# Chunk-major order of the attention score/PV units, and a new interleaving of the two halves in the post-attention step chain

A Trainium2 kernel in raw Bass, reviewed for correctness before it was run.

## The reference

~~~python
import numpy as np
import jax
import jax.numpy as jnp
def _softmax(x, axis=-1):
    return jax.nn.softmax(x, axis=axis)
def _gelu(x):
    return jax.nn.gelu(x, approximate=True)
def _silu(x):
    return jax.nn.silu(x)
def _sigmoid(x):
    return jax.nn.sigmoid(x)
def _layernorm(x, axis=-1, eps=1e-05):
    m = jnp.mean(x, axis=axis, keepdims=True)
    v = jnp.var(x, axis=axis, keepdims=True)
    return (x - m) / jnp.sqrt(v + eps)
def _scatter_add(tgt, idx, src, axis=0):
    return tgt.at[idx].add(src)
def _segment_sum(src, seg, n):
    return jax.ops.segment_sum(src, seg, n)
kernel_name = 'mk_perceiver_d1_seqx_r4_d4aa80'
def setup_inputs(seed: int=0):
    np.random.seed(seed)
    _w = jnp.asarray
    def _rec_inputs():
        import jax
        import jax.numpy as jnp
        _rk = jax.random.key(seed)
        x = -0.0002928 + 1 * jax.random.normal(jax.random.fold_in(_rk, 1), (8, 64, 256), jnp.float32)
        _lenS = 64 - jax.random.randint(jax.random.fold_in(_rk, 7), (8,), 0, max(1, 64 // 4) + 1, jnp.int32)
        _lenS2 = 1601 - jax.random.randint(jax.random.fold_in(_rk, 8), (8,), 0, max(1, 1601 // 4) + 1, jnp.int32)
        _ctx_1024P = jax.random.normal(jax.random.fold_in(_rk, 11), (8, 16, 256), jnp.float32)
        _ctx_1024c = jax.random.dirichlet(jax.random.fold_in(_rk, 511), 0.3 * jnp.ones((16,), jnp.float32), (8, 1601))
        _ctx_1024t = jnp.einsum('bsk,bkd->bsd', _ctx_1024c, _ctx_1024P)
        _ctx_1024t = _ctx_1024t * jax.lax.rsqrt(jnp.mean(jnp.square(_ctx_1024t)) + 1e-12) * 0.953939
        ctx_1024 = -1.39393e-06 + 0.999914 * (_ctx_1024t + 0.3 * jax.random.normal(jax.random.fold_in(_rk, 611), (8, 1601, 256), jnp.float32))
        return (x, ctx_1024)
    x, ctx_1024 = _rec_inputs()
    def _L0_xattn_setup():
        import jax, jax.numpy as jnp
        import numpy as np
        import math
        EPS = 1e-05
        def _layernorm(x, gamma, beta):
            mu = jnp.mean(x, axis=-1, keepdims=True)
            var = jnp.mean(jnp.square(x - mu), axis=-1, keepdims=True)
            return (x - mu) * jax.lax.rsqrt(var + EPS) * gamma + beta
        key = jax.random.key(seed)
        ks = jax.random.split(key, 8)
        B, Sq, Sk, D = (2, 512, 512, 256)
        s = 1.0 / math.sqrt(D)
        return {'Q': jax.random.normal(ks[0], (B, Sq, D), jnp.float32), 'K': jax.random.normal(ks[1], (B, Sk, D), jnp.float32), 'Wq': jax.random.normal(ks[2], (D, D), jnp.float32) * s, 'bq': jnp.zeros((D,), jnp.float32), 'Wk': jax.random.normal(ks[3], (D, D), jnp.float32) * s, 'bk': jnp.zeros((D,), jnp.float32), 'Wv': jax.random.normal(ks[4], (D, D), jnp.float32) * s, 'bv': jnp.zeros((D,), jnp.float32), 'Wo': jax.random.normal(ks[5], (D, D), jnp.float32) * s, 'bo': jnp.zeros((D,), jnp.float32), 'g0': jnp.ones((D,), jnp.float32), 'b0': jnp.zeros((D,), jnp.float32), 'g1': jnp.ones((D,), jnp.float32), 'b1': jnp.zeros((D,), jnp.float32)}
    _L0_xattn_all = _L0_xattn_setup()
    _L0_xattn_in = {k: v for k, v in _L0_xattn_all.items() if k in ('Wq', 'bq', 'Wk', 'bk', 'Wv', 'bv', 'Wo', 'bo', 'g0', 'b0', 'g1', 'b1')}
    del _L0_xattn_all
    def _L0_attn_setup():
        import jax, jax.numpy as jnp
        import numpy as np
        N_EMBD = 256
        QK_DIM = 16
        key = jax.random.key(seed)
        k1, k2, k3, k4, k5 = jax.random.split(key, 5)
        b, s = (8, 512)
        lim = 1.0 / np.sqrt(N_EMBD)
        return {'x': jax.random.normal(k1, (b, s, N_EMBD), dtype=jnp.float32), 'w_q': jax.random.uniform(k2, (QK_DIM, N_EMBD), minval=-lim, maxval=lim, dtype=jnp.float32), 'b_q': jax.random.uniform(k3, (QK_DIM,), minval=-lim, maxval=lim, dtype=jnp.float32), 'w_k': jax.random.uniform(k4, (QK_DIM, N_EMBD), minval=-lim, maxval=lim, dtype=jnp.float32), 'b_k': jax.random.uniform(k5, (QK_DIM,), minval=-lim, maxval=lim, dtype=jnp.float32)}
    _L0_attn_all = _L0_attn_setup()
    _L0_attn_in = {k: v for k, v in _L0_attn_all.items() if k in ('w_q', 'b_q', 'w_k', 'b_k')}
    del _L0_attn_all
    def _L0_ffn_setup():
        import jax, jax.numpy as jnp
        import numpy as np
        B, S, D, F, E = (4, 512, 256, 1024, 8)
        key = jax.random.key(seed)
        ks = jax.random.split(key, 7)
        s1 = 1.0 / np.sqrt(D)
        s2 = 1.0 / np.sqrt(F)
        x = jax.random.normal(ks[0], (B, S, D), dtype=jnp.float32)
        W1 = jax.random.uniform(ks[1], (E, D, F), jnp.float32, -s1, s1)
        b1 = jax.random.uniform(ks[2], (E, F), jnp.float32, -s1, s1)
        W2 = jax.random.uniform(ks[3], (E, F, D), jnp.float32, -s2, s2)
        b2 = jax.random.uniform(ks[4], (E, D), jnp.float32, -s2, s2)
        Wr = jax.random.uniform(ks[5], (D, E), jnp.float32, -s1, s1)
        br = jax.random.uniform(ks[6], (E,), jnp.float32, -s1, s1)
        return {'x': x, 'W1': W1, 'b1': b1, 'W2': W2, 'b2': b2, 'Wr': Wr, 'br': br}
    _L0_ffn_all = _L0_ffn_setup()
    _L0_ffn_in = {k: v for k, v in _L0_ffn_all.items() if k in ('W1', 'b1', 'W2', 'b2', 'Wr', 'br')}
    del _L0_ffn_all
    return {'x': x, 'ctx_1024': ctx_1024, 'L0_xattn_Wq': _L0_xattn_in['Wq'], 'L0_xattn_bq': _L0_xattn_in['bq'], 'L0_xattn_Wk': _L0_xattn_in['Wk'], 'L0_xattn_bk': _L0_xattn_in['bk'], 'L0_xattn_Wv': _L0_xattn_in['Wv'], 'L0_xattn_bv': _L0_xattn_in['bv'], 'L0_xattn_Wo': _L0_xattn_in['Wo'], 'L0_xattn_bo': _L0_xattn_in['bo'], 'L0_xattn_g0': _L0_xattn_in['g0'], 'L0_xattn_b0': _L0_xattn_in['b0'], 'L0_xattn_g1': _L0_xattn_in['g1'], 'L0_xattn_b1': _L0_xattn_in['b1'], 'L0_attn_w_q': _L0_attn_in['w_q'], 'L0_attn_b_q': _L0_attn_in['b_q'], 'L0_attn_w_k': _L0_attn_in['w_k'], 'L0_attn_b_k': _L0_attn_in['b_k'], 'L0_ffn_W1': _L0_ffn_in['W1'], 'L0_ffn_b1': _L0_ffn_in['b1'], 'L0_ffn_W2': _L0_ffn_in['W2'], 'L0_ffn_b2': _L0_ffn_in['b2'], 'L0_ffn_Wr': _L0_ffn_in['Wr'], 'L0_ffn_br': _L0_ffn_in['br']}
def reference(x, ctx_1024, L0_xattn_Wq, L0_xattn_bq, L0_xattn_Wk, L0_xattn_bk, L0_xattn_Wv, L0_xattn_bv, L0_xattn_Wo, L0_xattn_bo, L0_xattn_g0, L0_xattn_b0, L0_xattn_g1, L0_xattn_b1, L0_attn_w_q, L0_attn_b_q, L0_attn_w_k, L0_attn_b_k, L0_ffn_W1, L0_ffn_b1, L0_ffn_W2, L0_ffn_b2, L0_ffn_Wr, L0_ffn_br):
    import jax
    import jax.numpy as jnp
    def _L0_xattn_ref(Q, K, Wq, bq, Wk, bk, Wv, bv, Wo, bo, g0, b0, g1, b1):
        import jax, jax.numpy as jnp
        import numpy as np
        import math
        EPS = 1e-05
        def _layernorm(x, gamma, beta):
            mu = jnp.mean(x, axis=-1, keepdims=True)
            var = jnp.mean(jnp.square(x - mu), axis=-1, keepdims=True)
            return (x - mu) * jax.lax.rsqrt(var + EPS) * gamma + beta
        H = 16
        B, Sq, D = Q.shape
        dh = D // H
        Qp = Q @ Wq + bq
        Kp = K @ Wk + bk
        Vp = Kp @ Wv + bv
        Qh = Qp.reshape(B, Sq, H, dh).transpose(0, 2, 1, 3)
        Kh = Kp.reshape(B, -1, H, dh).transpose(0, 2, 1, 3)
        Vh = Vp.reshape(B, -1, H, dh).transpose(0, 2, 1, 3)
        scores = jnp.einsum('bhqd,bhkd->bhqk', Qh, Kh) / math.sqrt(dh)
        attn = jax.nn.softmax(scores, axis=-1)
        Oh = Qh + jnp.einsum('bhqk,bhkd->bhqd', attn, Vh)
        O = Oh.transpose(0, 2, 1, 3).reshape(B, Sq, D)
        O = _layernorm(O, g0, b0)
        O = O + jax.nn.gelu(O @ Wo + bo, approximate=False)
        O = _layernorm(O, g1, b1)
        return O
    def _L0_attn_ref(x, w_q, b_q, w_k, b_k):
        import jax, jax.numpy as jnp
        import numpy as np
        N_EMBD = 256
        QK_DIM = 16
        s = x.shape[-2]
        q = jnp.einsum('bsd,ed->bse', x, w_q) + b_q
        k = jnp.einsum('bsd,ed->bse', x, w_k) + b_k
        scale = 1.0 / jnp.sqrt(jnp.asarray(QK_DIM, dtype=x.dtype))
        mask = jnp.arange(s)[:, None] >= jnp.arange(s)[None, :]
        scores = jnp.einsum('bqe,bke->bqk', q, k) * scale
        scores = jnp.where(mask[None], scores, jnp.asarray(-10000.0, dtype=x.dtype))
        probs = jax.nn.softmax(scores, axis=-1)
        return jnp.einsum('bqk,bkv->bqv', probs, x)
    def _L0_ffn_ref(x, W1, b1, W2, b2, Wr, br):
        import jax, jax.numpy as jnp
        import numpy as np
        B, S, D, F, E = (4, 512, 256, 1024, 8)
        b, s, d = x.shape
        e = Wr.shape[1]
        logits = x @ Wr + br
        idx = jnp.argmax(logits, axis=-1)
        probs = jax.nn.softmax(logits, axis=-1)
        gates = jnp.take_along_axis(probs, idx[..., None], axis=-1)[..., 0]
        xf = x.reshape(-1, d)
        idxf = idx.reshape(-1)
        gf = gates.reshape(-1)
        out = jnp.zeros_like(xf)
        for ei in range(e):
            h = jax.nn.gelu(xf @ W1[ei] + b1[ei], approximate=False)
            y = h @ W2[ei] + b2[ei]
            mask = (idxf == ei).astype(xf.dtype)
            out = out + y * (gf * mask)[:, None]
        return out.reshape(b, s, d)
    x = x + _L0_xattn_ref(_layernorm(x, axis=-1), ctx_1024, L0_xattn_Wq, L0_xattn_bq, L0_xattn_Wk, L0_xattn_bk, L0_xattn_Wv, L0_xattn_bv, L0_xattn_Wo, L0_xattn_bo, L0_xattn_g0, L0_xattn_b0, L0_xattn_g1, L0_xattn_b1)
    x = x + _L0_attn_ref(_layernorm(x, axis=-1), L0_attn_w_q, L0_attn_b_q, L0_attn_w_k, L0_attn_b_k)
    x = x + _L0_ffn_ref(_layernorm(x, axis=-1), L0_ffn_W1, L0_ffn_b1, L0_ffn_W2, L0_ffn_b2, L0_ffn_Wr, L0_ffn_br)
    return x
_drawn_inputs = setup_inputs
def setup_inputs(seed=0):
    import zlib
    import numpy as np
    out = dict(_drawn_inputs(seed))
    spreads = {'L0_xattn_bq': (0.0, 0.1),
     'L0_xattn_bk': (0.0, 0.1),
     'L0_xattn_bv': (0.0, 0.1),
     'L0_xattn_bo': (0.0, 0.1),
     'L0_xattn_g0': (1.0, 0.2),
     'L0_xattn_b0': (0.0, 0.1),
     'L0_xattn_g1': (1.0, 0.2),
     'L0_xattn_b1': (0.0, 0.1)}
    factors = {'L0_attn_b_q': 8.0,
     'L0_attn_b_k': 64.0,
     'L0_ffn_b1': 26.882,
     'L0_ffn_b2': 8.0,
     'L0_ffn_br': 8.0}
    for name, (base, spread) in spreads.items():
        noise = np.random.default_rng([zlib.crc32(name.encode()), seed]).standard_normal(out[name].shape)
        drawn = base * np.exp(spread * noise) if base else spread * noise
        out[name] = jnp.asarray(drawn.astype(out[name].dtype))
    for name, factor in factors.items():
        out[name] = (out[name] * factor).astype(out[name].dtype)
    return out
~~~

## The kernel before

This version passed the check below.

Parts that the change does not touch are left out, as marked.

~~~python
from contextlib import ExitStack
import concourse.bass as bass
from concourse import mybir
F32 = mybir.dt.float32
BF16 = mybir.dt.bfloat16
ALU = mybir.AluOpType
ACT = mybir.ActivationFunctionType
AX = mybir.AxisListType
ET = mybir.EngineType
EPS = 1e-5
def perceiver_kernel(nc, x, ctx_in, Wq, bq, Wk, bk, Wv, bv, Wo, bo, g0, b0, g1, b1,
                     w_q, b_q, w_k, b_k, W1, fb1, W2, fb2, Wr, br, out):
    NB, SQ, D = x.shape
    SK = ctx_in.shape[1]
    H, DH = 16, D // 16
    P = 128
    KD = D // P
    NT = NB * SQ // P
    T = NB * SQ
    KT = -(-SK // P)
    KL = SK - (KT - 1) * P
    CH = 4
    NC = -(-KT // CH)
    HG = H // 2
    NPJ = HG // 2
    FC = NC - 1
    UG = NPJ * FC + 1
    UB = 2 * UG
    NV = -(-KT // 2)
    NTR = KD * NC
    NKP = 2 * NC
    QR = 6 * DH
    KR = QR + 3
    VW = DH + 1
    RP = 4
    assert KT == FC * CH + 1 and NPJ * P <= 512
    RR = 4
    E_, F_ = W1.shape[0], W1.shape[2]
    FT = F_ // P
    QD = w_q.shape[0]
    NS = NT + E_ - 1
    assert NS % 2 == 1
    def width(c):
        return min(CH * P, SK - c * CH * P)
    def keys(t):
        return min(P, SK - t * P)
    def unit(u):
        if u < UG - 1:
            j, c = divmod(u, FC)
            return [(j, c * CH + t, t) for t in range(CH)]
        return [(j, KT - 1, j) for j in range(NPJ)]
    def ring_free(n, b, first):
        if n >= RP:
            return b * UB + n - RP + 1
        if first:
            return None
        return (b - 1) * UB + max(m for m in range(UB) if m % RP == n) + 1
    ctx = ExitStack()
    with ctx:
        def sb(name, shape, dt=F32):
            return ctx.enter_context(nc.sbuf_tensor(name, shape, dt))
        def sem(name):
            return ctx.enter_context(nc.semaphore(name))
        bank = [ctx.enter_context(nc.psum_tensor(f"bank{n}", [P, 512], F32)) for n in range(8)]
        bkT = [bank[0], bank[1]]
        bkV = [bank[2], bank[1]]
        bkX = [bank[3], bank[4]]
        bkS = [bank[5], bank[6]]
        bkK = [bank[5], bank[6], bank[3], bank[4]]
        bkH = [bank[2], bank[3], bank[6], bank[7]]
        bkO = bank[7]
        q_scr = nc.dram_tensor("q_parts", [3, D, T], BF16, kind="Internal").ap()
        k_scr = nc.dram_tensor("k_parts", [3, D, SK], BF16, kind="Internal").ap()
        x_scr = nc.dram_tensor("x_slots", [NS * P, D], F32, kind="Internal").ap()
        a_scr = nc.dram_tensor("a_slots", [NS * P, D + 2], F32, kind="Internal").ap()
        ident = sb("ident", [P, P])
        identb = sb("identb", [P, P], BF16)
        wq_sb = sb("wq_sb", [P, KD, D])
        wk_sb = sb("wk_sb", [P, KD, D])
        wv_sb = sb("wv_sb", [P, KD, D])
        wo_sb = sb("wo_sb", [P, KD, D])
        wkv = sb("wkv", [P, KD, D])
        bqc = sb("bqc", [P, KD])
        bqs = sb("bqs", [P, KD])
        bkc = sb("bkc", [P, KD])
        rows = sb("rows", [P, 7, D])
        bkv = sb("bkv", [P, D])
        x_sb = sb("x_sb", [P, NT, D])
        xn = sb("xn", [P, NT, D])
        xnT = sb("xnT", [P, KD, T])
        qtok = sb("qtok", [P, NT, D])
        st = sb("st", [P, NT, 6])
        mv = sb("mv", [P, NT, 2])
        rstd = sb("rstd", [P, NT])
        ve = sb("ve", [P, NT])
        nwt = sb("nwt", [P, NT])
        half = sb("half", [P, NT])
        oall = sb("oall", [SQ, NB, D])
        wqk = sb("wqk", [QD, 2, D])
        wqkT = sb("wqkT", [P, 2, KD, QD])
        bqk = sb("bqk", [QD, 2])
        wr_sb = sb("wr_sb", [P, KD, E_])
        br_row = sb("br_row", [P, E_])
        b1_rows = sb("b1_rows", [E_ * FT, P])
        b1c = sb("b1c", [P, E_ * FT])
        b2_sb = sb("b2_sb", [E_, D])
        iota = sb("iota", [P, NS])
        iota8 = iota[:, 0:E_]
        before = sb("before", [P, P])
        all1 = sb("all1", [P, P])
        lower = sb("lower", [P, E_, E_])
        empty = sb("empty", [P, D + 2])
        number = sb("number", [P, NT], mybir.dt.int32)
        most = sb("most", [P, SQ])
        least = sb("least", [P, SQ])
        attn = ExitStack()
        def ab(name, shape, dt=F32):
            return attn.enter_context(nc.sbuf_tensor(name, shape, dt))
        cx = ab("cx", [P, KT, D])
        cxT = ab("cxT", [P, KD, SK])
        kp = [ab(f"kp{n}", [P, KD, SK], BF16) for n in range(3)]
        res = ab("res", [P, RR, CH * P])
        kst = ab("kst", [KR, H, SK], BF16)
        qst = ab("qst", [QR, H, T], BF16)
        qb = ab("qb", [KR, H, SQ], BF16)
        vaug = ab("vaug", [P, KT, H, VW])
        osb = ab("osb", [P, H // 4 * P])
        setup = ExitStack()
        def setup_sb(name, shape, dt=F32):
            return setup.enter_context(nc.sbuf_tensor(name, shape, dt))
        wkT = setup_sb("wkT", [P, KD, D])
        qf = setup_sb("qf", [P, KD, T])
        qp = [setup_sb(f"qp{n}", [P, KD, T], BF16) for n in range(3)]
        setup.close()
        prob = ab("prob", [P, RP, CH * P])
        mx = ab("mx", [P, H // 2, NC])
        nm = ab("nm", [P, NPJ])
        nr = ab("nr", [P, NPJ])
        mpt = ab("mpt", [P, NPJ, 4], BF16)
        rec = ab("rec", [P, H // 4, 2])
        attn.close()
        o_sb = sb("o_sb", [P, NT, D])
        u_sb = sb("u_sb", [P, NT, D])
        q2T = sb("q2T", [QD, T])
        k2T = sb("k2T", [QD, T])
        sc = sb("sc", [P, NT, SQ])
        s4 = sb("s4", [P, NT])
        r4 = sb("r4", [P, NT])
        pblk = sb("pblk", [P, NT, P])
        pT = sb("pT", [P, NT, P])
        lg = sb("lg", [P, NT, E_])
        ex = sb("ex", [P, NT, E_])
        gates = sb("gates", [P, NT, E_])
        gT = sb("gT", [E_, T])
        extra = sb("extra", [P, NT, D + 2])
        chosen = sb("chosen", [P, NT, E_])
        earlier = sb("earlier", [P, NT + 1, E_])
        ntiles = sb("ntiles", [P, E_])
        scan = sb("scan", [P, E_, E_])
        base = sb("base", [P, E_])
        rank = sb("rank", [P, NT, E_])
        slot_f = sb("slot_f", [P, NT])
        slot = sb("slot", [P, NT], mybir.dt.uint32)
        past = sb("past", [P, NS, E_])
        expert_f = sb("expert_f", [P, NS])
        expert = sb("expert", [P, NS], mybir.dt.int32)
        w1_sb = [sb(f"w1_sb{n}", [P, KD, F_]) for n in range(2)]
        w2_sb = [sb(f"w2_sb{n}", [P, FT, D]) for n in range(2)]
        xg = sb("xg", [P, 2, D])
        xgT = sb("xgT", [P, KD, P])
        h_sb = sb("h_sb", [P, F_])
        hT = sb("hT", [P, FT, P])
        eg = sb("eg", [P, 2, D + 2])
        id_u = sb("id_u", [P, 2, 1], mybir.dt.uint32)
        y_sb = sb("y_sb", [P, 2, D])
        s_const = sem("s_const")
        s_ones = sem("s_ones")
        s_kones = sem("s_kones")
        l_x = sem("l_x")
        l_wk = sem("l_wk")
        l_w = sem("l_w")
        l_rows = sem("l_rows")
        s_chain = sem("s_chain")
        s_var = sem("s_var")
        s_pow = sem("s_pow")
        s_half = sem("s_half")
        s_xn = sem("s_xn")
        s_xtr = sem("s_xtr")
        s_xT = sem("s_xT")
        s_wtr = sem("s_wtr")
        s_wT = sem("s_wT")
        s_wkvp = sem("s_wkvp")
        s_wkv = sem("s_wkv")
        s_bqs = sem("s_bqs")
        s_qps = sem("s_qps")
        s_qf = sem("s_qf")
        s_qtp = sem("s_qtp")
        s_qt = sem("s_qt")
        s_qparts = sem("s_qparts")
        l_qw = sem("l_qw")
        l_qst = sem("l_qst")
        l_ctx = [sem(f"l_ctx{c}") for c in range(NC)]
        s_tr = sem("s_tr")
        s_ctxT = [sem(f"s_ctxT{k}") for k in range(KD)]
        s_kproj = sem("s_kproj")
        s_k1 = sem("s_k1")
        s_res = sem("s_res")
        s_k2 = sem("s_k2")
        s_k3 = sem("s_k3")
        l_kw = [sem(f"l_kw{g}") for g in range(2)]
        l_kst = [sem(f"l_kst{g}") for g in range(2)]
        s_qb = sem("s_qb")
        s_v = sem("s_v")
        s_vev = sem("s_vev")
        s_ms = sem("s_ms")
        s_mx = sem("s_mx")
        s_mp = sem("s_mp")
        s_mstep = sem("s_mstep")
        s_rec = sem("s_rec")
        s_mtr = sem("s_mtr")
        s_mrow = sem("s_mrow")
        s_st = sem("s_st")
        s_exp = sem("s_exp")
        s_pv = sem("s_pv")
        s_ocp = sem("s_ocp")
        s_otr = sem("s_otr")
        s_oev = sem("s_oev")
        l_xa = [sem(f"l_xa{h}") for h in range(2)]
        l_small = sem("l_small")
        s_iota = sem("s_iota")
        s_pz = sem("s_pz")
        s_xb = sem("s_xb")
        s_smallT = sem("s_smallT")
        s_smallc = sem("s_smallc")
        s_o1 = sem("s_o1")
        s_wo = sem("s_wo")
        s_gelu = sem("s_gelu")
        s_nT = sem("s_nT")
        s_nTc = sem("s_nTc")
        s_xn2 = sem("s_xn2")
        s_qk = sem("s_qk")
        s_qkc = sem("s_qkc")
        s_sc = sem("s_sc")
        s_sub = sem("s_sub")
        s_sexp = sem("s_sexp")
        s_pblk = sem("s_pblk")
        s_pT = sem("s_pT")
        s_pTc = sem("s_pTc")
        s_att = sem("s_att")
        s_xn3 = sem("s_xn3")
        s_lg = sem("s_lg")
        s_lsub = sem("s_lsub")
        s_lexp = sem("s_lexp")
        s_gate = sem("s_gate")
        s_gT = sem("s_gT")
        s_gTc = sem("s_gTc")
        s_b2 = sem("s_b2")
        l_w1 = [sem(f"l_w1_{n}") for n in range(2)]
        l_w2 = [sem(f"l_w2_{n}") for n in range(2)]
        s_zero = sem("s_zero")
        s_route = sem("s_route")
        l_zero = sem("l_zero")
        s_chosen = sem("s_chosen")
        s_rank = sem("s_rank")
        s_slot = sem("s_slot")
        s_expert = sem("s_expert")
        l_slots = sem("l_slots")
        l_xg = [sem(f"l_xg{n}") for n in range(2)]
        s_xg = sem("s_xg")
        s_xgT = sem("s_xgT")
        s_h = sem("s_h")
        s_hc = sem("s_hc")
        s_ht = sem("s_ht")
        s_gelu2 = sem("s_gelu2")
        s_y = sem("s_y")
        s_yc = sem("s_yc")
        s_acc = sem("s_acc")
        l_extra = sem("l_extra")
        l_eg = [sem(f"l_eg{n}") for n in range(2)]
        l_out = [sem(f"l_out{n}") for n in range(2)]
        chain = [0]
        norms = [0]
        transposed = [0]
        turned = [0]
        turned_at = {}
        def link(dve, ins):
            chain[0] += 1
            ins.then_inc(s_chain, 1)
            dve.wait_ge(s_chain, chain[0])
        def norm_stats(dve, src, tiles):
            for t in tiles:
                ins = dve.bn_stats(st[:, t, :], src[:, t, :])
            link(dve, ins)
            for t in tiles:
                ins = dve.bn_aggr(mv[:, t, :], st[:, t, :])
            link(dve, ins)
            dve.tensor_scalar(ve[:, tiles[0]:tiles[-1] + 1], mv[:, tiles[0]:tiles[-1] + 1, 1], EPS, None, ALU.add
                              ).then_inc(s_var, 1)
        def norm_factor(dve, tiles):
            at = slice(tiles[0], tiles[-1] + 1)
            norms[0] += 1
            dve.wait_ge(s_pow, norms[0])
            link(dve, dve.scalar_tensor_tensor(out=nwt[:, at], in0=rstd[:, at], scalar=-0.5, in1=rstd[:, at],
                                               op0=ALU.mult, op1=ALU.mult))
            link(dve, dve.tensor_tensor(nwt[:, at], nwt[:, at], ve[:, at], ALU.mult))
            link(dve, dve.scalar_tensor_tensor(out=rstd[:, at], in0=nwt[:, at], scalar=1.5, in1=rstd[:, at],
                                               op0=ALU.add, op1=ALU.mult))
        def norm_apply(dve, dst, src, tiles, done):
            for t in tiles:
                dve.tensor_scalar(dst[:, t, :], src[:, t, :], mv[:, t, 0:1], rstd[:, t:t + 1],
                                  ALU.subtract, ALU.mult).then_inc(done, 1)
        def norm_apply_gain(dve, dst, src, tiles, gain, added):
            for t in tiles:
                ins = dve.scalar_tensor_tensor(out=u_sb[:, t, :], in0=src[:, t, :], scalar=mv[:, t, 0:1],
                                               in1=rows[:, gain, :], op0=ALU.subtract, op1=ALU.mult)
            link(dve, ins)
            for t in tiles:
                ins = dve.scalar_tensor_tensor(out=dst[:, t, :], in0=u_sb[:, t, :], scalar=rstd[:, t:t + 1],
                                               in1=added(t), op0=ALU.mult, op1=ALU.add)
            return ins
        def pool_pow(pool, n, tiles):
            at = slice(tiles[0], tiles[-1] + 1)
            pool.wait_ge(s_var, n)
            pool.tensor_tensor(rstd[:, at], ve[:, at], half[:, at], ALU.pow).then_inc(s_pow, 1)
        def tiles_of(h):
            return list(range(h * NT // 2, (h + 1) * NT // 2))
        CHAIN_EARLY = {1: "a0", 4: "a1", 6: "a2", 8: "a3"}
        CHAIN = [("g", 0), ("b0", 0), ("a0", 1), ("b1", 0), ("a1", 1), ("b2", 0), ("a2", 1), ("c0", 0), ("a3", 1),
                 ("c1", 0), ("g", 1), ("c2", 0), ("c3", 0), ("b0", 1), ("c4", 0), ("b1", 1), ("c5", 0), ("c6", 0),
                 ("b2", 1), ("d0", 0), ("c0", 1), ("d1", 0), ("c1", 1), ("d2", 0), ("c2", 1), ("d3", 0), ("c3", 1),
                 ("c4", 1), ("c5", 1), ("c6", 1), ("d0", 1), ("d1", 1), ("d2", 1), ("d3", 1)]
        def over_tiles(eng_type, step):
            step(0, 0, True)
            with nc.Fori(0, (NS - 3) // 2, engines=(eng_type,)) as i:
                step(2 * i + 1, 1, True)
                step(2 * i + 2, 0, True)
            step(NS - 2, 1, False)
            step(NS - 1, 0, False)
        def tail_loads(sp):
            sp.wait_ge(s_v, NB * NV)
            for g in range(2):
                sp.wait_ge(l_kw[g], NB * 48)
            for h in range(2):
                sp.wait_ge(s_oev, (h + 1) * NB // 2)
                for odd in range(2):
                    sp.dma_start(o_sb[odd * SQ:(odd + 1) * SQ, tiles_of(h)[0]:tiles_of(h)[-1] + 1, :],
                                 oall[:, h * NB // 2 + odd:(h + 1) * NB // 2:2, :]).then_inc(l_xa[h], 16)
            sp.wait_ge(s_zero, 2)
            sp.dma_start(x_scr.rearrange("(s p) d -> p s d", p=P),
                         empty[:, 0:D].unsqueeze(1).broadcast_to([P, NS, D])).then_inc(l_zero, 16)
            sp.dma_start(a_scr.rearrange("(s p) d -> p s d", p=P),
                         empty[:, :].unsqueeze(1).broadcast_to([P, NS, D + 2])).then_inc(l_zero, 16)
            def load_w1(e, ring):
                sp.dma_start(w1_sb[ring][:, :, :], W1[e].rearrange("a (k p) f -> p (a k) f", p=P)
                             ).then_inc(l_w1[ring], 16)
            def load_w2(e, ring):
                sp.dma_start(w2_sb[ring][:, :, :], W2[e].rearrange("a (f p) d -> p (a f) d", p=P)
                             ).then_inc(l_w2[ring], 16)
            def expert_of(tile):
                return bass.ds(sp.value_load(expert[0:1, bass.ds(tile, 1)], min_val=0, max_val=E_ - 1), 1)
            load_w1(slice(0, 1), 0)
            load_w2(slice(0, 1), 0)
            sp.wait_ge(s_expert, 1)
            e = expert_of(1)
            sp.wait_ge(l_slots, NT * 16)
            for s in range(2):
                sp.dma_start(xg[:, s, :], x_scr[s * P:(s + 1) * P, :]).then_inc(l_xg[s], 16)
            load_w1(e, 1)
            load_w2(e, 1)
            sp.wait_ge(l_extra, NT * 16)
            for s in range(2):
                sp.dma_start(eg[:, s, :], a_scr[s * P:(s + 1) * P, :]).then_inc(l_eg[s], 16)
            def step(s, ring, more):
                if more:
                    e = expert_of(s + 2)
                    sp.wait_ge(s_xg, s + 1)
                    sp.dma_start(xg[:, ring, :], x_scr[bass.ds((s + 2) * P, P), :]).then_inc(l_xg[ring], 16)
                    sp.wait_ge(s_h, 2 * s + 2)
                    load_w1(e, ring)
                if more:
                    sp.wait_ge(s_y, s + 1)
                    load_w2(e, ring)
                    sp.wait_ge(s_yc, s + 1)
                    sp.dma_start(eg[:, ring, :], a_scr[bass.ds((s + 2) * P, P), :]).then_inc(l_eg[ring], 16)
            over_tiles(ET.SP, step)
            for ring in range(2):
                sp.wait_ge(l_out[ring], (NS + 1 - ring) // 2 * 16)
        def tail_pool(pool):
            pool.wait_ge(l_rows, 16 * 7)
            pool.wait_ge(s_xn, NT)
            pool.tensor_tensor(x_sb[:, :, :], x_sb[:, :, :], rows[:, 6:7, :].broadcast_to([P, NT, D]), ALU.add
                               ).then_inc(s_xb, 1)
            pool.memset(most[:, :], 3e38).then_inc(s_route, 1)
            pool.memset(least[:, :], -3e38).then_inc(s_route, 1)
            pool.memset(empty[:, 0:D + 1], 0.0).then_inc(s_zero, 1)
            pool.memset(empty[:, D + 1:D + 2], float(T)).then_inc(s_zero, 1)
            for n in range(NS):
                pool.memset(iota[:, n:n + 1], float(n)).then_inc(s_iota, 1)
            pool.iota(number[:, :], pattern=[[P, NT]], base=0, channel_multiplier=1).then_inc(s_iota, 1)
            pool.memset(all1[:, :], 1.0).then_inc(s_route, 1)
            pool.memset(before[:, :], 1.0).then_inc(s_route, 1)
            pool.memset(lower[:, :, :], 1.0).then_inc(s_route, 1)
            pool.wait_ge(s_route, 5)
            pool.affine_select(out=before[:, :], in_=before[:, :], compare_op=ALU.is_gt, fill=0.0, base=0,
                               pattern=[[1, P]], channel_multiplier=-1).then_inc(s_route, 1)
            pool.affine_select(out=lower[:, :, :], in_=lower[:, :, :], compare_op=ALU.is_gt, fill=0.0, base=0,
                               pattern=[[1, E_], [-1, E_]], channel_multiplier=0).then_inc(s_route, 1)
            n = 7
            for odd in range(2):
                r = slice(odd * SQ, (odd + 1) * SQ)
                for m in (most, least):
                    pool.wait_ge(s_route, n)
                    pool.affine_select(out=m[r, :], in_=m[r, :], compare_op=ALU.is_ge, fill=-10000.0, base=0,
                                       pattern=[[-1, SQ]], channel_multiplier=1).then_inc(s_route, 1)
                    n += 1
            pool.wait_ge(s_route, n)
            pool.wait_ge(s_v, NB * NV)
            pool.memset(pblk[:, :, :], 0.0).then_inc(s_pz, 1)
            powers = [1]
            for step, h in [(step, 0) for step in CHAIN_EARLY.values()] + CHAIN:
                if step in ("a0", "b0", "b1", "c6"):
                    powers[0] += 1
                    pool_pow(pool, powers[0], tiles_of(h))
            pool.wait_ge(l_zero, 32)
            pool.wait_ge(s_xn3, NT)
            pool.wait_ge(s_slot, 1)
            for t in range(NT):
                pool.indirect_dma_start(x_scr[:, :], bass.IndirectOffsetOnAxis(ap=slot[:, t:t + 1], axis=0),
                                        xn[:, t, :], None).then_inc(l_slots, 16)
            pool.wait_ge(s_acc, 1)
            for t in range(NT):
                pool.indirect_dma_start(a_scr[:, :], bass.IndirectOffsetOnAxis(ap=slot[:, t:t + 1], axis=0),
                                        extra[:, t, :], None).then_inc(l_extra, 16)
            for s in range(NS):
                ring = s % 2
                pool.wait_ge(s_yc, s + 1)
                pool.indirect_dma_start(out.rearrange("b s d -> (b s) d"),
                                        bass.IndirectOffsetOnAxis(ap=id_u[:, ring, :], axis=0),
                                        y_sb[:, ring, :], None, bounds_check=T - 1, oob_is_err=False
                                        ).then_inc(l_out[ring], 16)
        def half_cols(h):
            return slice(h * T // 2, (h + 1) * T // 2)
        def chain_act(act, step, h):
            bX, bY = bank[1 + 2 * h], bank[2 + 2 * h]
            tt = slice(tiles_of(h)[0], tiles_of(h)[-1] + 1)
            if step in ("a2", "c0", "d1"):
                transposed[0] += 1
                act.wait_ge(s_nT, transposed[0])
                act.activation(xnT[:, :, half_cols(h)],
                               (bY if step == "d1" else bX)[:, :].rearrange("p (k t) -> p k t", k=KD), ACT.Copy
                               ).then_inc(s_nTc, 1)
            elif step == "g":
                act.wait_ge(s_wo, h + 1)
                act.activation(o_sb[:, tt, :], bY[:, :].rearrange("p (t d) -> p t d", d=D), ACT.Gelu
                               ).then_inc(s_gelu, 1)
            elif step == "c1":
                act.wait_ge(s_qk, h + 1)
                for a, dst in enumerate((q2T, k2T)):
                    act.activation(dst[:, half_cols(h)], bY[0:QD, a * T // 2:(a + 1) * T // 2], ACT.Identity,
                                   bias=bqk[:, a:a + 1]).then_inc(s_qkc, 1)
            elif step == "c3":
                act.wait_ge(s_sub, h + 1)
                act.activation(sc[:, tt, :], sc[:, tt, :], ACT.Exp).then_inc(s_sexp, 1)
            elif step == "c5":
                act.wait_ge(s_pT, h + 1)
                act.activation(pT[:, tt, :], bY[:, 0:T // 2].rearrange("p (t k) -> p t k", k=P), ACT.Copy
                               ).then_inc(s_pTc, 1)
            elif step == "d3":
                act.wait_ge(s_lsub, h + 1)
                act.activation(ex[:, tt, :], lg[:, tt, :], ACT.Exp).then_inc(s_lexp, 1)
        def tail_act(act):
            for step, h in CHAIN:
                chain_act(act, step, h)
            act.wait_ge(s_gT, 1)
            act.activation(gT[:, :], bank[4][0:E_, :], ACT.Copy).then_inc(s_gTc, 1)
            act.wait_ge(s_expert, 1)
            def step(s, ring, more):
                e = act.value_load(expert[0:1, bass.ds(s, 1)], min_val=0, max_val=E_ - 1)
                for f in range(FT):
                    if f % 2 == 0:
                        act.wait_ge(s_ht, s * FT // 2 + f // 2 + 1)
                    act.activation(hT[:, f, :], bkH[f // 2][:, f % 2 * P:(f % 2 + 1) * P], ACT.Gelu,
                                   bias=b1c[:, bass.ds(e * FT + f, 1)]).then_inc(s_gelu2, 1)
            over_tiles(ET.Activation, step)
        def chain_pe(pe, step, h):
            bX, bY = bank[1 + 2 * h], bank[2 + 2 * h]
            if step in ("a2", "c0", "d1"):
                pe.wait_ge(*{"a2": (s_o1, h + 1), "c0": (s_xn2, (h + 1) * NT // 2), "d1": (s_xn3, (h + 1) * NT // 2)}[step])
                for k in range(KD):
                    for n, t in enumerate(tiles_of(h)):
# ... lines 491 to 494 left out
                turned_at[step, h] = turned[0]
            elif step == "a3":
                pe.wait_ge(s_nTc, turned_at["a2", h])
                for n, t in enumerate(tiles_of(h)):
                    for k in range(KD):
# ... lines 500 to 503 left out
                mm.then_inc(s_wo, 1)
            elif step == "c1":
                pe.wait_ge(s_nTc, turned_at["c0", h])
                for a in range(2):
                    for k in range(KD):
                        mm = pe.matmul(bY[0:QD, a * T // 2:(a + 1) * T // 2], wqkT[:, a, k, :], xnT[:, k, half_cols(h)],
                                       start=(a == 0 and k == 0), stop=(k == KD - 1), skip_group_check=True)
                mm.then_inc(s_qk, 1)
            elif step == "c2":
                pe.wait_ge(s_qkc, 2 * h + 2)
                for n, t in enumerate(tiles_of(h)):
# ... lines 515 to 518 left out
                mm.then_inc(s_sc, 1)
            elif step == "c5":
                pe.wait_ge(s_pblk, h + 1)
                for n, t in enumerate(tiles_of(h)):
                    mm = pe.transpose(bY[:, n * P:(n + 1) * P], pblk[:, t, :], ident[:, :])
                mm.then_inc(s_pT, 1)
            elif step == "c6":
                pe.wait_ge(s_pTc, h + 1)
                for n, t in enumerate(tiles_of(h)):
# ... lines 528 to 536 left out
        def tail_pe(pe):
            for step, h in CHAIN:
                chain_pe(pe, step, h)
            pe.wait_ge(s_chosen, 1)
# ... lines 541 to 596 left out
        def chain_dve(dve, step, h):
# ... lines 598 to 600 left out
            n = len(tiles)
            if step == "a0":
                dve.wait_ge(l_xa[h], 32)
                link(dve, dve.tensor_tensor(o_sb[:, tt, :], o_sb[:, tt, :], qtok[:, tt, :], ALU.add))
                norm_stats(dve, o_sb, tiles)
            elif step == "a1":
                norm_factor(dve, tiles)
                norm_apply_gain(dve, xn, o_sb, tiles, 3, lambda t: rows[:, 4, :]).then_inc(s_o1, 1)
            elif step == "b0":
                dve.wait_ge(s_gelu, h + 1)
                dve.wait_ge(s_o1, h + 1)
                link(dve, dve.tensor_tensor(o_sb[:, tt, :], o_sb[:, tt, :], xn[:, tt, :], ALU.add))
                norm_stats(dve, o_sb, tiles)
            elif step == "b1":
                norm_factor(dve, tiles)
                dve.wait_ge(s_xb, 1)
                link(dve, norm_apply_gain(dve, x_sb, o_sb, tiles, 5, lambda t: x_sb[:, t, :]))
                norm_stats(dve, x_sb, tiles)
            elif step == "b2":
                norm_factor(dve, tiles)
                norm_apply(dve, xn, x_sb, tiles, s_xn2)
            elif step == "c3":
                dve.wait_ge(s_sc, h + 1)
                dve.wait_ge(s_route, 11)
# ... lines 625 to 631 left out
                dve.tensor_tensor(sc[:, tt, :], sc[:, tt, :], s4[:, tt].unsqueeze(2).broadcast_to(wide),
                                  ALU.subtract).then_inc(s_sub, 1)
            elif step == "c4":
                dve.wait_ge(s_sexp, h + 1)
                link(dve, dve.tensor_reduce(s4[:, tt], sc[:, tt, :], AX.X, ALU.add))
# ... lines 637 to 642 left out
                ins.then_inc(s_pblk, 1)
            elif step == "c6":
                dve.wait_ge(s_att, h + 1)
                link(dve, dve.tensor_tensor(x_sb[:, tt, :], bX[:, :].rearrange("p (t d) -> p t d", d=D),
# ... lines 647 to 675 left out
        def tail_dve(dve):
            for step, h in CHAIN:
                chain_dve(dve, step, h)
            wide = [P, NT, E_]
# ... lines 680 to 766 left out
        TAIL_ORDER = []
# ... lines 768 to 777 left out
        def _(sp):
# ... lines 779 to 784 left out
            sp.dma_start(bqc[:, :], bq.rearrange("(k p) -> p k", p=P), allow_slow_non_contiguous=True).then_inc(l_w, 16)
            for n, vec in enumerate((bq, bv, bo, g0, b0, g1, b1)):
                sp.dma_start(rows[:, n, :], vec.rearrange("(a n) -> a n", a=1).broadcast_to([P, D])
                             ).then_inc(l_rows, 16)
# ... lines 789 to 831 left out
        def _(pool):
# ... lines 833 to 844 left out
            def body(i, first):
                if not first:
                    pool.wait_ge(s_qb, i)
                for k in range(NKP):
                    g, c = divmod(k, NC)
                    pool.wait_ge(s_k2, i * NKP + k + 1)
                    if not first and c == 0:
# ... lines 852 to 868 left out
        def _(act):
# ... lines 870 to 881 left out
            def body(i, first, order, more):
                for kind, n in order:
                    if kind == "chain":
                        chain_act(act, n, 0)
                    if kind == "t":
                        c, kt = divmod(n, KD)
                        act.wait_ge(s_tr, i * NTR + n + 1)
                        if kt == 1:
# ... lines 890 to 897 left out
                    elif kind == "k":
                        g, c = divmod(n, NC)
                        act.wait_ge(s_kproj, i * NKP + n + 1)
                        if c == 0 and not first:
# ... lines 902 to 962 left out
        def _(pe):
            pe.wait_ge(s_const, 4)
            def body(i, first, order):
                for kind, n in order:
                    if kind == "chain":
                        chain_pe(pe, n, 0)
                    if kind == "t":
                        c, kt = divmod(n, KD)
                        if kt == 0:
                            pe.wait_ge(l_ctx[c], i * 16 + 16)
# ... lines 973 to 984 left out
                    elif kind == "k":
                        g, c = divmod(n, NC)
                        if not g:
                            for k in range(KD):
# ... lines 989 to 1016 left out
                    elif kind == "b":
                        g, u = divmod(n, UG)
                        if u == 0:
                            pe.wait_ge(l_kst[g], i * 96 + 96)
# ... lines 1021 to 1025 left out
                        if u < UG - 1:
                            j, c = divmod(u, FC)
                            parts = [(j, c * CH * P, CH * P, 0)]
                        else:
                            parts = [(j, (KT - 1) * P, KL, j * KL) for j in range(NPJ)]
                        for j, key, w, at in parts:
                            for e in range(2):
# ... lines 1033 to 1036 left out
                    elif kind == "m":
# ... lines 1038 to 1042 left out
                        else:
                            pe.wait_ge(s_mrow, 2 * i + 1)
                        for j in range(NPJ):
                            mm = pe.transpose(bank[0][:, 0:HG * SQ // 2].bitcast(BF16)[0:3, j * P:(j + 1) * P],
                                              mpt[:, j, 0:3], identb[:, :])
                        mm.then_inc(s_mtr, 1)
                    elif kind == "s":
                        b = i if n < UG else i - 1
                        g, u = divmod(n, UG)
                        if u == 0:
                            pe.wait_ge(s_mrow, 2 * b + g + 1)
# ... lines 1054 to 1067 left out
                    elif kind == "a":
                        b = i if n < UG else i - 1
                        g, u = divmod(n, UG)
                        if n == 0:
                            pe.wait_ge(s_vev, i * NV + NV)
# ... lines 1073 to 1075 left out
                        for j, t, place in unit(u):
                            jj = g * NPJ + j
                            r = 64 * (jj % 2)
                            mm = pe.matmul(bkO[r:r + 2 * VW, (jj // 2) * P:(jj // 2 + 1) * P],
# ... lines 1080 to 1147 left out
        def _(dve):
# ... lines 1149 to 1152 left out
            def body(i, first, order):
                for kind, n in order:
# ... lines 1155 to 1163 left out
                    elif kind == "k":
                        g, c = divmod(n, NC)
                        w = width(c)
                        at = slice(c * CH * P, c * CH * P + w)
# ... lines 1168 to 1177 left out
                    elif kind == "b":
                        g, u = divmod(n, UG)
                        dve.wait_ge(s_ms, i * UB + n + 1)
                        if u < UG - 1:
                            j, c = divmod(u, FC)
                            dve.tensor_reduce(mx[:, g * NPJ + j, c:c + 1], bkX[n % 2][:, :], AX.X, ALU.max
                                              ).then_inc(s_mx, 1)
                        else:
                            dve.tensor_reduce(mx[:, g * NPJ:(g + 1) * NPJ, FC],
                                              bkX[n % 2][:, 0:NPJ * KL].rearrange("p (j k) -> p j k", j=NPJ),
                                              AX.X, ALU.max).then_inc(s_mx, 1)
                    elif kind == "p":
# ... lines 1190 to 1192 left out
                        m0 = i * 8 + n * 4
                        dve.tensor_reduce(nm[:, :], mx[:, n * NPJ:(n + 1) * NPJ, :], AX.X, ALU.max, negate=True
                                          ).then_inc(s_mstep, 1)
                        dve.wait_ge(s_mstep, m0 + 1)
# ... lines 1197 to 1243 left out
_INS = ["x", "ctx_1024", "L0_xattn_Wq", "L0_xattn_bq", "L0_xattn_Wk", "L0_xattn_bk", "L0_xattn_Wv", "L0_xattn_bv",
# ... lines 1245 to 1247 left out
def kernel(**inputs):
# ... lines 1249 to 1254 left out
    for name in _INS:
        a = _np.ascontiguousarray(inputs[name])
        arrays[f"in_{name}"] = a
        args.append(nc.dram_tensor(f"in_{name}", a.shape, _mybir.dt.from_np(a.dtype), kind="ExternalInput").ap())
    shape = inputs["x"].shape
    args.append(nc.dram_tensor("out_0", shape, _mybir.dt.float32, kind="ExternalOutput").ap())
# ... lines 1261 to 1264 left out
~~~

## The change

The attention units of one head group now go chunk by chunk over the four head pairs, instead of finishing one head pair before the next. The post-attention chain is re-interleaved so that half 1 reaches its first normalisation, transpose and output projection (`a1`, `a2`, `a3`) earlier. Half 0's work then fills the gaps while half 1's GELU and matmuls run. PE, ACT, DVE and Pool all walk the same `CHAIN` list, so their programs follow the new order without other edits.

~~~diff
--- before.py
+++ after.py
@@ -45,9 +45,9 @@
     def keys(t):
         return min(P, SK - t * P)
     def unit(u):
         if u < UG - 1:
-            j, c = divmod(u, FC)
+            c, j = divmod(u, NPJ)
             return [(j, c * CH + t, t) for t in range(CH)]
         return [(j, KT - 1, j) for j in range(NPJ)]
     def ring_free(n, b, first):
         if n >= RP:
@@ -324,10 +324,10 @@
             pool.tensor_tensor(rstd[:, at], ve[:, at], half[:, at], ALU.pow).then_inc(s_pow, 1)
         def tiles_of(h):
             return list(range(h * NT // 2, (h + 1) * NT // 2))
         CHAIN_EARLY = {1: "a0", 4: "a1", 6: "a2", 8: "a3"}
-        CHAIN = [("g", 0), ("b0", 0), ("a0", 1), ("b1", 0), ("a1", 1), ("b2", 0), ("a2", 1), ("c0", 0), ("a3", 1),
-                 ("c1", 0), ("g", 1), ("c2", 0), ("c3", 0), ("b0", 1), ("c4", 0), ("b1", 1), ("c5", 0), ("c6", 0),
+        CHAIN = [("g", 0), ("b0", 0), ("a0", 1), ("a1", 1), ("b1", 0), ("b2", 0), ("a2", 1), ("a3", 1), ("c0", 0),
+                 ("g", 1), ("c1", 0), ("c2", 0), ("b0", 1), ("c3", 0), ("c4", 0), ("b1", 1), ("c5", 0), ("c6", 0),
                  ("b2", 1), ("d0", 0), ("c0", 1), ("d1", 0), ("c1", 1), ("d2", 0), ("c2", 1), ("d3", 0), ("c3", 1),
                  ("c4", 1), ("c5", 1), ("c6", 1), ("d0", 1), ("d1", 1), ("d2", 1), ("d3", 1)]
         def over_tiles(eng_type, step):
             step(0, 0, True)
~~~

## The check

The check is the build for the chip, then a run in the instruction-level simulator with its race detector on. The run must end, and the outputs must be finite and agree with the reference within bounds. The ways it can end:

A. it passes
B. a data race: two accesses to the same memory (SBUF, PSUM or DRAM) that nothing orders, a PSUM bank conflict among them
C. a semaphore race: a wait that different increments can meet, or an increment or clear that is not ordered with a wait and can change what the wait sees
D. deadlock or hang: instructions wait on each other for ever, whether the build finds the cycle, the simulator stops, or the run times out
E. NaN or inf turns up in an output or on the way
F. wrong values: finite, but they differ from the reference by more than the check allows
G. a read of memory that was never written or still holds another tile's data, or an access out of bounds
H. the build refuses the kernel: no space, an operand or instruction that the hardware rules do not allow, or a check of the builder such as low-precision accumulation
I. the chip stops the program with an error

## The review, before the run

**Unit order.** With SK = 1601, KT = 13, KL = 65, NPJ = 4, FC = 3 and UG = 13. `c, j = divmod(u, NPJ)` over u = 0..11 gives c in 0..2 and j in 0..3, each pair once. Unit 12 is unchanged.

- The "b" pass keeps its own `j, c = divmod(u, FC)` in both PE and DVE. It fills `mx` for all pairs before "p", so the two orders need not match.
- `prob` ring accounting (`ring_free`) goes by n, not by content.
- `s` waits for `s_mrow` once per group at u == 0, and `a` waits for all of `s_vev` at n == 0. Neither depends on the order inside a group.
- The PV groups share `bkO`. Already in the old order, unit 12 added to every pair after later pairs had begun. A start on every pair's t = 0 would therefore have cleared earlier bits and failed before.
- A start tied to the first pair in each row block and to t = 0 works in both orders, since j = 0 and j = 1 still come first in their row blocks. That flag is in omitted lines, so a small doubt remains.

**Chain: PE and ACT.**
- The new order a2(1), a3(1), c0(0), g(1), c1(0) is consistent. `turned_at["a2", 1]` is set before a3(1) uses it.
- g(1) needs `s_wo` >= 2, which a3(1) gives earlier on PE. Halves use banks 1/2 and 3/4 and separate `xnT` columns.
- b0(1) waits for `s_gelu` >= 2 after g(1). No wait cycle appears.

**Chain: the normalisation counters (least trust).** Stats and factors are matched by position only. `norm_stats` increments `s_var`. Pool runs `pool_pow` in chain order over a0, b0, b1, c6 and increments `s_pow`. `norm_factor` does `norms[0] += 1` and `dve.wait_ge(s_pow, norms[0])`. This is right only if factors are consumed in the order in which stats are produced.

Initial norm = 1, and a0(0)/a1(0) = 2.

- Old order: stats b0(0) = 3, a0(1) = 4, b1(0) = 5. Factors b1(0) = 3, a1(1) = 4, b2(0) = 5. These match.
- New order: the stats are still b0(0) = 3, a0(1) = 4, b1(0) = 5. The factors are now a1(1) = 3, b1(0) = 4, b2(0) = 5.

So a1(1) waits for `s_pow` >= 3, which is Pool's power for half 0. It then reads and rewrites `rstd[:, 2:4]` (NT = 4, half 1 is tiles 2 and 3). Pool's write of those columns is power 4: `pool.tensor_tensor(rstd[:, at], ve[:, at], half[:, at], ALU.pow)`.

That write waits for `s_var` >= 4, raised by the DVE instruction directly before a1(1). Nothing puts the write before DVE's read. Nothing puts it after either, because Pool does not wait for a1(1). The read-write and the write-write pair on `rstd[:, 2:4]` are both unordered.

The wait for power 4 comes only in the next factor, b1(0), which itself merely waits for more than it needs.

The `ve` columns are exposed too. Their last write increments `s_var`, not `s_chain`, and was previously covered by the wait on Pool. The Trainium skill's VectorE page says that the pipeline drain does not make a same-engine read-after-write safe.

If the run went on, a1(1) could use half 1's `rstd` from the initial layernorm and give wrong values. The race detector should report the unordered access first.

From b2(0) on, the order matches again: b0(1)/b1(1) = 6, b1(1)/b2(1) = 7, c6(0)/d0(0) = 8.

`s_pow` and `s_var` each have one incrementing engine, in order, so this is not a semaphore race. It is a threshold one too low for the data. Allocations and operand shapes do not change.

Chances: A 5%, B 84%, C 2%, D 2%, E 1%, F 5%, G 0.5%, H 0.4%, I 0.1%.

Forecast: B.

## The result

The version failed with a data race.

~~~text
RaceCondition: Single-core race (core 0)
WRITE(rstd) without proper synchronization with prior op READ(rstd) which is DVE instruction #531, but this WRITE is only synchronized with DVE instructions through #530.
Prior Instruction I-3689 : DVE TensorScalarPtr wait:S[s_pow]>=3 out=[dt.float32@nwt_set+2:[[4, 128], [1, 2]]] in=[dt.float32@rstd_set+2:[[4, 128], [1, 2]], -0.5, dt.float32@rstd_set+2:[[4, 128], [1, 2]]] op0=AluOpType.mult reverse0=False op1=AluOpType.mult reverse1=False apply_transpose=False is_tensor_scalar_addr=False is_scalar_tensor_tensor=True is_tensor_tensor_scan=False negate_second_output=False  update:S[s_chain]++1
Current Instruction I-456 :  PL TensorTensor wait:S[s_var]>=4 out=[dt.float32@rstd_set+2:[[4, 128], [1, 2]]] in=[dt.float32@ve_set+2:[[4, 128], [1, 2]], dt.float32@half_set+2:[[4, 128], [1, 2]]] op=AluOpType.pow  update:S[s_pow]++1
~~~

## The repair

A later version passed the same check. Against the failing version:

~~~diff
--- before.py
+++ after.py
@@ -274,38 +274,40 @@
         s_gelu2 = sem("s_gelu2")
         s_y = sem("s_y")
         s_yc = sem("s_yc")
         s_acc = sem("s_acc")
         l_extra = sem("l_extra")
         l_eg = [sem(f"l_eg{n}") for n in range(2)]
         l_out = [sem(f"l_out{n}") for n in range(2)]
         chain = [0]
         norms = [0]
+        norm_of = {}
         transposed = [0]
         turned = [0]
         turned_at = {}
         def link(dve, ins):
             chain[0] += 1
             ins.then_inc(s_chain, 1)
             dve.wait_ge(s_chain, chain[0])
         def norm_stats(dve, src, tiles):
             for t in tiles:
                 ins = dve.bn_stats(st[:, t, :], src[:, t, :])
             link(dve, ins)
             for t in tiles:
                 ins = dve.bn_aggr(mv[:, t, :], st[:, t, :])
             link(dve, ins)
+            norms[0] += 1
+            norm_of[tiles[0]] = norms[0]
             dve.tensor_scalar(ve[:, tiles[0]:tiles[-1] + 1], mv[:, tiles[0]:tiles[-1] + 1, 1], EPS, None, ALU.add
                               ).then_inc(s_var, 1)
         def norm_factor(dve, tiles):
             at = slice(tiles[0], tiles[-1] + 1)
-            norms[0] += 1
-            dve.wait_ge(s_pow, norms[0])
+            dve.wait_ge(s_pow, norm_of[tiles[0]])
             link(dve, dve.scalar_tensor_tensor(out=nwt[:, at], in0=rstd[:, at], scalar=-0.5, in1=rstd[:, at],
                                                op0=ALU.mult, op1=ALU.mult))
             link(dve, dve.tensor_tensor(nwt[:, at], nwt[:, at], ve[:, at], ALU.mult))
             link(dve, dve.scalar_tensor_tensor(out=rstd[:, at], in0=nwt[:, at], scalar=1.5, in1=rstd[:, at],
                                                op0=ALU.add, op1=ALU.mult))
         def norm_apply(dve, dst, src, tiles, done):
             for t in tiles:
                 dve.tensor_scalar(dst[:, t, :], src[:, t, :], mv[:, t, 0:1], rstd[:, t:t + 1],
                                   ALU.subtract, ALU.mult).then_inc(done, 1)
~~~

## Which parts matter

Each of these was run through the same check:

- only the part of the repair at lines 283 to 283 (from `transposed = [0]`) of the failing version: failed with a data race, as before
- the repair without its part at lines 301 to 302 (from `norms[0] += 1`) of the failing version: deadlocked ("DeadlockException: Deadlock detected! / simulate(): machine quiescent with 28 timeline(s) still parked — deadlock: /   core 0 I-1538: parked on DeviceAcquire { device: Engine { engine: PE, component: WAIT_STAGE }, role: OTHER, parts: DeviceParts { mask: 65535, mode: 0 } }")

## Why

**The fault.** Two lines that each make sense alone disagree about order. `norm_factor` chose its threshold by counting its own calls: `norms[0] += 1` and `dve.wait_ge(s_pow, norms[0])`. Pool numbers its powers in the order of the steps that end in statistics, `if step in ("a0", "b0", "b1", "c6")`. The threshold is right only while factors are consumed in the order in which statistics are produced. The new `CHAIN` puts `("a1", 1)` before `("b1", 0)`, which breaks that.

**The count.** Two norms precede `CHAIN`: the initial one, and half 0's early `a0`/`a1`.

| | power 3 | power 4 | power 5 |
|---|---|---|---|
| statistics, both versions | b0(0) | a0(1) | b1(0) |
| factors before the change | b1(0) | a1(1) | b2(0) |
| factors after the change | a1(1) | b1(0) | b2(0) |

So a1(1) waits for power 3, which is half 0's, while its own power is number 4. The message shows exactly this. The DVE instruction carries `wait:S[s_pow]>=3` and reads `rstd_set+2`, two columns. With NT = 4 those are tiles 2 and 3, half 1. The Pool instruction carries `wait:S[s_var]>=4` and writes the same two columns.

With respect to DVE, Pool's write is ordered only through the `ve` instruction that raises `s_var` to 4. That is the last DVE compute instruction before a1(1)'s first one, which fits "only synchronized with DVE instructions through #530" against a read at #531. The read is listed as the prior operation, so in the reported order DVE took the old `rstd`.

**The repair.** `norm_stats` now takes the number and stores it under the first tile of the group: `norms[0] += 1` and `norm_of[tiles[0]] = norms[0]`. `norm_factor` looks it up: `dve.wait_ge(s_pow, norm_of[tiles[0]])`. Then a1(1) waits for 4 and b1(0) for 3, whatever the order of the factors. One entry per half is enough, because a half's factor comes before its next statistics. This is a cure: the wait now stands between Pool's write and DVE's reads and rewrite of the same columns.

**What the partial runs show.** `norm_of = {}` alone raced as before, as it must, since nothing reads it.

The repair without its part at lines 301 to 302 of the failing version keeps the old increment and wait in `norm_factor` while `norm_stats` also increments. Each norm then adds two. In DVE's program order come the first statistics (count 1), the first factor's wait, now `s_pow` >= 2, and only later the second statistics. In Pool's order, power 1 precedes power 2, and power 2 waits for `s_var` >= 2, which DVE's second statistics raise. DVE waits for Pool's power 2, and Pool waits for an instruction behind DVE's own wait. The printed message names a parked PE instruction, so this chain is worked out from the code. The increment must move out of `norm_factor`, not be added beside it.

**What has nothing to do with it.** The repair leaves `c, j = divmod(u, NPJ)` and the new `CHAIN` as they are, and it passes. The unit order therefore plays no part in this failure, and to pass this check the step order needed only the right threshold.

**Not settled.** Putting `("b1", 0)` back before `("a1", 1)` should also restore the match; not run. How far the output would have drifted is unknown, because the run stopped at the race.

## On a chip

Yes, it could do harm on a chip: the Trainium skill's architecture overview says that engines run in parallel, synchronise only through semaphores, and that unsynchronised access to the same memory is a real hazard. By the code, a1(1) may take half 1's old `rstd` into its correction step and scale the layernorm wrongly, or Pool's late write may replace the corrected value with the raw power. Which of these happens depends on timing, and no chip run is shown.

## The review in hindsight

The forecast was right and named the same pair that the tool reported. The deciding step was to treat the counters as matched "by position only" and to write out both sequences: "The factors are now a1(1) = 3, b1(0) = 4, b2(0) = 5." That gave the thresholds 3 and 4 and the columns `rstd[:, 2:4]` seen in the message.

One claim was too strong: "The `ve` columns are exposed too." The review cited the VectorE page for a same-engine read-after-write, but that page also says that one intervening DVE op removes the stale read. In `norm_factor` the first `nwt` instruction, with its `s_chain` wait, stands between the write of `ve` and the read of it. No run shows a fault on `ve`.

The small doubt about PSUM start flags in the reordered units was fair, since those lines are left out, but it did not come true: the repair keeps that order and passes.

## What to carry to other kernels

When a step list is reordered, look for counters that are bumped once per call at build time and used as wait thresholds. Write the producer's numbers and the consumer's numbers side by side in the new order, because a swap on one side alone can leave a wait that is met too early. Taking the number where the producer is emitted, and looking it up by the data it covers, keeps each threshold tied to its data when the consumers move. Check still that the signalling engine counts in the same order, and that no entry is overwritten before its lookup. Move such an increment rather than duplicate it: counting on both sides here ended in deadlock.
